# Decay-masked retention layer with gated output and routed LoRA feed-forward

A Trainium2 kernel in raw Bass, and a series of changes to it. Each change is traced through the code, then its result is given.

The kernel normalises 1024 tokens and transposes them into a float32r pair `xhi`, `xlo`. It then runs 32 heads as 16 groups of two heads, each group having four steps, one per head and batch. The sync engine streams weight chunks through five `raw` slots. The scalar engine makes most of the hi parts and the gpsimd engine the lo parts of the weights, while the tensor engine computes projections, scores, attention and output sums in eight PSUM banks and the vector engine applies the decay table, the other lo subtractions and the sums into `acc`. Group 0 is written out and groups 1 to 15 run in a `Fori` on each engine but sync, whose `Fori` covers all 16; a tail adds the base feed-forward and the top-2 LoRA experts. All ordering between engines comes from counted semaphores, whose wait values inside the groups are mostly expressions in `g` and `s`.

## The inputs

The reference program's inputs, by name, type and shape:

~~~text
L0_attn_hidden_states: float32 [2, 512, 512]
L0_attn_qkv_w: float32 [12288, 512]
L0_attn_out_w: float32 [512, 4096]
L0_attn_gate_w: float32 [4096, 512]
L0_attn_norm_w: float32 [4096]
L0_ffn_W_base: float32 [512, 512]
L0_ffn_b_base: float32 [512]
L0_ffn_W_router: float32 [8, 512]
L0_ffn_A: float32 [8, 16, 512]
L0_ffn_B: float32 [8, 512, 16]
~~~

## The kernel

This version passes the check below.

~~~python
from contextlib import ExitStack
import concourse.bass as bass
from concourse import mybir
F32 = mybir.dt.float32
F32R = mybir.dt.float32r
ALU = mybir.AluOpType
ACT = mybir.ActivationFunctionType
AX = mybir.AxisListType
P = 128
BATCH, SEQ, HID = 2, 512, 512
HEADS, D = 32, 128
KC = HID // P
TB = SEQ // P
NTB = BATCH * TB
GH = 2
GROUPS = HEADS // GH
STEPS = GH * BATCH
EXPERTS, RANK, TOP_K = 8, 16, 2
ER = EXPERTS * RANK
LORA_SCALING = 32 / RANK
EPS = 1e-5
V_AT = (1, 1 + TB)
PROJ = 3 * STEPS + NTB
PROJ0 = (0, 3 + TB, 2 * (3 + TB), 2 * (3 + TB) + 3)
SPLIT = TB - 1
P_LEN = tuple(SEQ - P * j for j in range(TB))
P_AT = tuple(sum(P_LEN[:j]) for j in range(TB))
P_COLS = sum(P_LEN[:SPLIT])
ORDER = (3, 0, 1, 2)
FIRST_CHUNKS = 5
CONSTS = 5
RAW_SLOTS = 5
GROUP_CHUNKS = 10
SLOPES = tuple(2.0 ** (-8.0 / HEADS * (h + 1)) * (1.0 - 1 / (32 - 1 + 1e-5) + 1e-5) for h in range(HEADS))
def at_least(eng, sem, value):
    if isinstance(value, int) and value <= 0:
        return
    eng.wait_ge(sem, value)
def build(nc, x, w_chunks, norm_w, a_router, b_base, slopes, out):
    x_tok = x.rearrange("b (t p) c -> p (b t) c", p=P)
    out_tok = out.rearrange("b (t p) c -> p (b t) c", p=P)
    ctx = ExitStack()
    with ctx:
        def sb(name, shape, dt=F32):
            return ctx.enter_context(nc.sbuf_tensor(name, shape, dt))
        def bank(name):
            return ctx.enter_context(nc.psum_tensor(name, [P, 512], F32))
        def sem(name):
            return ctx.enter_context(nc.semaphore(name))
        xhi = sb("xhi", [P, KC, BATCH * SEQ], F32R)
        xlo = sb("xlo", [P, KC, BATCH * SEQ], F32R)
        acc = sb("acc", [P, NTB, HID])
        decay = sb("decay", [P, HEADS, 2 * P])
        table = sb("table", [P, SEQ])
        raw = sb("raw", [P, RAW_SLOTS, 512])
        qkg_hi = [sb(f"qkg_hi{i}", [P, 3, KC * P], F32R) for i in range(GH)]
        qkg_lo = [sb(f"qkg_lo{i}", [P, 3, KC * P], F32R) for i in range(GH)]
        wv_hi = sb("wv_hi", [P, 2, 512], F32R)
        wv_lo = sb("wv_lo", [P, 2, 512], F32R)
        wo_hi = sb("wo_hi", [P, GH, HID], F32R)
        wo_lo = sb("wo_lo", [P, GH, HID], F32R)
        qf = sb("qf", [P, SEQ])
        kf = sb("kf", [P, SEQ])
        q_hi = sb("q_hi", [P, SEQ], F32R)
        q_lo = sb("q_lo", [P, SEQ], F32R)
        k_hi = sb("k_hi", [P, SPLIT * P], F32R)
        k_lo = sb("k_lo", [P, SPLIT * P], F32R)
        vf = [sb(f"vf{i}", [P, GH * D]) for i in range(SPLIT)]
        v_hi = [sb(f"v_hi{b}", [P, SPLIT, GH * D], F32R) for b in range(BATCH)]
        v_lo = [sb(f"v_lo{b}", [P, SPLIT, GH * D], F32R) for b in range(BATCH)]
        v_last = [sb(f"v_last{b}", [P, GH * D]) for b in range(BATCH)]
        pf = sb("pf", [P, sum(P_LEN)])
        p_hi = sb("p_hi", [P, P_COLS], F32R)
        p_lo = sb("p_lo", [P, P_COLS], F32R)
        tanh_g = sb("tanh_g", [P, SEQ])
        square = sb("square", [P, SEQ])
        gated = sb("gated", [P, SEQ])
        g_hi = [sb(f"g_hi{s}", [P, SEQ], F32R) for s in range(STEPS)]
        g_lo = [sb(f"g_lo{s}", [P, SEQ], F32R) for s in range(STEPS)]
        sum_sq = sb("sum_sq", [P, BATCH, SEQ])
        ident = sb("ident", [P, P])
        ones = sb("ones", [P, 1])
        slope = sb("slope", [P, HEADS])
        far = sb("far", [P, 2, HEADS])
        norm = sb("norm", [P, HEADS])
        half_norm = sb("half_norm", [P, HEADS])
        minus_half = sb("minus_half", [P, NTB])
        stats = sb("stats", [P, NTB, 6])
        mean_var = sb("mean_var", [P, NTB, 2])
        rs = sb("rs", [P, 4, NTB])
        diff = square[:, 0:2 * P]
        free = decay[:, :, :].rearrange("p h n -> p (h n)")
        taken = [0]
        def take(*shape):
            n = 1
            for d in shape:
                n *= d
            part = free[:, taken[0]:taken[0] + n]
            taken[0] += n
            if len(shape) == 1:
                return part
            names = "abc"[:len(shape)]
            sizes = {k: d for k, d in zip(names, shape)}
            return part.rearrange(f"p ({' '.join(names)}) -> p {' '.join(names)}", **sizes)
        x_again = take(NTB, HID)
        ar = take(KC, ER + EXPERTS)
        base_b = take(HID)
        h_keep = take(NTB, ER)
        sm = [take(NTB, EXPERTS) for _ in range(8)]
        sm1 = [take(NTB) for _ in range(8)]
        xf = [qf, kf, pf[:, 0:HID], pf[:, HID:2 * HID]]
        hw_hi = g_hi[0:2]
        hw_lo = g_lo[0:2]
        proj = [bank(f"proj{i}") for i in range(2)]
        score = [bank(f"score{i}") for i in range(3)]
        att = bank("att")
        outp = [bank(f"outp{i}") for i in range(2)]
        S = {j: score[i % 3][:, 0:P_LEN[j]] for i, j in enumerate(ORDER)}
        turn = [score[0], score[1], att, outp[0]]
        ffn = [proj[0], proj[1], score[2], outp[0], outp[1], att, score[0], score[1]]
        x_in = [sem(f"x_in{t}") for t in range(NTB)]
        slope_in = sem("slope_in")
        raw_in = [sem(f"raw_in{i}") for i in range(RAW_SLOTS)]
        norm_in = sem("norm_in")
        again_in = sem("again_in")
        consts = sem("consts")
        diff_made = sem("diff_made")
        decay_made = sem("decay_made")
        ln = sem("ln")
        pow_ready = sem("pow_ready")
        pow_done = sem("pow_done")
        xn_ready = sem("xn_ready")
        turned = sem("turned")
        xhi_done = sem("xhi_done")
        xlo_done = sem("xlo_done")
        acc_zero = sem("acc_zero")
        whi_done = sem("whi_done")
        wlo_done = sem("wlo_done")
        proj_ready = sem("proj_ready")
        proj_free = sem("proj_free")
        qhi_done = sem("qhi_done")
        qlo_done = sem("qlo_done")
        khi_done = sem("khi_done")
        klo_done = sem("klo_done")
        vhi_done = sem("vhi_done")
        vlo_done = sem("vlo_done")
        gate_done = sem("gate_done")
        table_done = sem("table_done")
        scores_ready = sem("scores_ready")
        masked = sem("masked")
        phi_done = sem("phi_done")
        plo_done = sem("plo_done")
        att_ready = sem("att_ready")
        gated_done = sem("gated_done")
        ghi_done = sem("ghi_done")
        glo_done = sem("glo_done")
        square_done = sem("square_done")
        summed = sem("summed")
        out_ready = sem("out_ready")
        acc_done = sem("acc_done")
        late_in = sem("late_in")
        xf_done = sem("xf_done")
        h_ready = sem("h_ready")
        h_read = sem("h_read")
        route = sem("route")
        route_act = sem("route_act")
        rms_ready = sem("rms_ready")
        hw_done = sem("hw_done")
        hw_turned = sem("hw_turned")
        hwhi_done = sem("hwhi_done")
        hwlo_done = sem("hwlo_done")
        xb_done = sem("xb_done")
        part_done = sem("part_done")
        ffn_ready = sem("ffn_ready")
        result_done = sem("result_done")
        stored = sem("stored")
        def chunk(kind, i, c):
            hi, lo = {"qkg": (qkg_hi[i], qkg_lo[i]), "v": (wv_hi, wv_lo), "o": (wo_hi, wo_lo)}[kind]
            return hi[:, c, :], lo[:, c, :]
        def first_weights():
            return [chunk("qkg", 0, 0), chunk("v", 0, 0), chunk("v", 0, 1), chunk("qkg", 0, 1), chunk("qkg", 0, 2)]
        def weights():
            return [chunk("qkg", 1, 0), chunk("qkg", 1, 1), chunk("qkg", 1, 2), chunk("o", 0, 0), chunk("o", 0, 1),
                    chunk("qkg", 0, 0), chunk("v", 0, 0), chunk("qkg", 0, 1), chunk("qkg", 0, 2), chunk("v", 0, 1)]
        CHUNKS_OF_STEP = (2, 2, 3, 3)
        def slot_bank(s, k):
            return (PROJ0[s] + k) % 2
        block = ctx.enter_context(nc.Block())
        @block.sync
        def _(sp):
            def load(q, slot):
                sp.dma_start(raw[:, slot, :], w_chunks[bass.ds(q, 1)].rearrange("a p n -> (a p) n")).then_inc(raw_in[slot], 16)
            for t in range(NTB):
                sp.dma_start(acc[:, t, :], x_tok[:, t, :]).then_inc(x_in[t], 16)
                if t == TB - 1:
                    load(0, 0)
            for q in range(1, FIRST_CHUNKS):
                load(q, q)
            with sp.Fori(0, GROUPS) as g:
                for c in range(GROUP_CHUNKS):
                    sp.wait_ge(wlo_done, GROUP_CHUNKS * g + c + 1)
                    load(GROUP_CHUNKS * g + FIRST_CHUNKS + c, c % RAW_SLOTS)
            sp.wait_ge(table_done, 3 * HEADS)
            sp.dma_start(ar, a_router).then_inc(late_in, 16)
            sp.dma_start(base_b, b_base.rearrange("(a h) -> a h", a=1).to_broadcast([P, HID])).then_inc(again_in, 16)
            sp.dma_start(x_again, x_tok).then_inc(again_in, 16)
            for t in range(NTB):
                sp.wait_ge(result_done, t + 1)
                sp.dma_start(out_tok[:, t, :], acc[:, t, :]).then_inc(stored, 16)
            sp.wait_ge(stored, 16 * NTB)
        @block.gpsimd
        def _(pool):
            pool.iota(diff, pattern=[[-1, 2 * P]], base=0, channel_multiplier=1,
                      allow_small_or_imprecise_dtypes=True).then_inc(diff_made, 1)
            pool.wait_ge(diff_made, 1)
            pool.affine_select(out=diff, in_=diff, compare_op=ALU.is_ge, fill=-1e6, base=0,
                               pattern=[[1, 2 * P]], channel_multiplier=-1).then_inc(diff_made, 1)
            pool.memset(ident[:], 0.0).then_inc(consts, 1)
            pool.wait_ge(consts, 1)
            pool.affine_select(out=ident[:], in_=ident[:], compare_op=ALU.not_equal, fill=1.0, base=0,
                               pattern=[[-1, P]], channel_multiplier=1).then_inc(consts, 1)
            pool.memset(minus_half[:], -0.5).then_inc(consts, 1)
            pool.memset(ones[:], 1.0).then_inc(consts, 1)
            pool.memset(sum_sq[:], 0.0).then_inc(consts, 1)
            def power(n, cols):
                pool.wait_ge(consts, 3)
                pool.wait_ge(pow_ready, n)
                pool.tensor_tensor(rs[:, 1, cols], rs[:, 0, cols], minus_half[:, cols], ALU.pow).then_inc(pow_done, 1)
            def split_lo(hi, lo, n, slot):
                pool.wait_ge(whi_done, n + 1)
                pool.tensor_tensor(lo, raw[:, slot, :], hi.bitcast(F32), ALU.subtract).then_inc(wlo_done, 1)
            first = first_weights()
            power(1, slice(0, TB))
            pool.wait_ge(raw_in[0], 16)
            pool.tensor_copy(first[0][0], raw[:, 0, :]).then_inc(whi_done, 1)
            for n, (hi, lo) in enumerate(first):
                split_lo(hi, lo, n, n)
                if n == 2:
                    power(2, slice(TB, NTB))
            pool.wait_ge(turned, NTB)
            pool.memset(acc[:], 0.0).then_inc(acc_zero, 1)
            def add_square(n, b):
                pool.wait_ge(square_done, n + 1)
                at_least(pool, summed, n)
                pool.tensor_tensor(sum_sq[:, b, :], sum_sq[:, b, :], square[:], ALU.add).then_inc(summed, 1)
            pool.wait_ge(consts, CONSTS)
            def group(g, first=False):
                chunks = weights()
                c = 0
                for s in range(STEPS):
                    n = STEPS * g + s
                    for i in range(CHUNKS_OF_STEP[s]):
                        if i == 1 and not (first and s == 0):
                            add_square(n - 1, (s - 1) % 2)
                        hi, lo = chunks[c]
                        split_lo(hi, lo, GROUP_CHUNKS * g + FIRST_CHUNKS + c, c % RAW_SLOTS)
                        c += 1
            group(0, first=True)
            with pool.Fori(1, GROUPS) as g:
                group(g)
            add_square(STEPS * GROUPS - 1, 1)
            pool.wait_ge(again_in, 32)
            for t in range(NTB):
                pool.tensor_tensor(x_again[:, t, :], x_again[:, t, :], base_b[:], ALU.add).then_inc(xb_done, 1)
            power(3, slice(0, NTB))
        @block.scalar
        def _(act):
            act.dma_start(slope[:], slopes.rearrange("(a h) -> a h", a=1).to_broadcast([P, HEADS])).then_inc(slope_in, 16)
            act.dma_start(norm[:], norm_w).then_inc(norm_in, 16)
            act.preload_act_table_set("exp_and_others")
            act.wait_ge(diff_made, 2)
            def decays(heads):
                for h in heads:
                    act.activation(decay[:, h, :], diff, ACT.Exp, scale=SLOPES[h]).then_inc(decay_made, 1)
            def transposed_hi(b):
                for t in range(b * TB, (b + 1) * TB):
                    act.wait_ge(turned, t + 1)
                    act.activation(xhi[:, :, t * P:(t + 1) * P], turn[t % 4][:, :].rearrange("p (c n) -> p c n", c=KC),
                                   ACT.Copy).then_inc(xhi_done, 1)
            def split_hi(hi, slot):
                act.activation(hi, raw[:, slot, :], ACT.Copy).then_inc(whi_done, 1)
            decays(range(20))
            transposed_hi(0)
            act.wait_ge(whi_done, 1)
            for n in range(1, FIRST_CHUNKS):
                act.wait_ge(raw_in[n], 16)
                split_hi(first_weights()[n][0], n)
                if n == 2:
                    decays(range(20, HEADS))
                    act.wait_ge(slope_in, 16)
                    for i in range(2):
                        act.activation(far[:, i, :], slope[:], ACT.Exp, scale=-float(P * (i + 1))).then_inc(decay_made, 1)
            act.preload_act_table_set("silu_and_others")
            def group(g, first=False):
                chunks = weights()
                c = 0
                for s in range(STEPS):
                    n = STEPS * g + s
                    h, b = s // 2, s % 2
                    slot = PROJ * g + PROJ0[s]
                    last = not (first and s == 0)
                    def weight():
                        nonlocal c
                        act.wait_ge(raw_in[c % RAW_SLOTS], 16 * (2 * g + 2 + c // RAW_SLOTS))
                        if c == 0:
                            at_least(act, proj_ready, PROJ * g)
                            if first:
                                act.wait_ge(wlo_done, FIRST_CHUNKS)
                        if c == 3:
                            at_least(act, out_ready, NTB * g)
                        if c == 5:
                            act.wait_ge(proj_ready, PROJ * g + PROJ0[2])
                        split_hi(chunks[c][0], c % RAW_SLOTS)
                        c += 1
                    act.wait_ge(proj_ready, slot + 1)
                    at_least(act, scores_ready, TB * n)
                    act.activation(qf[:], proj[slot_bank(s, 0)][:, :], ACT.Silu).then_inc(proj_free, 1)
                    if last:
                        weight()
                    act.wait_ge(proj_free, slot + 1)
                    act.activation(q_hi[:], qf[:], ACT.Copy).then_inc(qhi_done, 1)
                    if last:
                        act.wait_ge(att_ready, n)
                        at_least(act, summed, n - 1)
                        act.activation(square[:], att[:, :], ACT.Square).then_inc(square_done, 1)
                    if last:
                        weight()
                        act.wait_ge(gated_done, n)
                        if s == 1:
                            at_least(act, out_ready, NTB * g - TB)
                        if s == 2:
                            at_least(act, out_ready, NTB * g)
                        act.activation(g_hi[(s - 1) % STEPS][:], gated[:], ACT.Copy).then_inc(ghi_done, 1)
                    if s < BATCH:
                        at_least(act, att_ready, STEPS * g - 1 + s)
                        for t in range(TB + 1):
                            if t < TB:
                                act.wait_ge(proj_ready, slot + 2 + t)
                                if t < SPLIT:
                                    at_least(act, vlo_done, SPLIT * (BATCH * g + s - 1) + t + 1)
                                act.activation(vf[t][:] if t < SPLIT else v_last[s][:],
                                               proj[slot_bank(s, 1 + t)][:, 0:GH * D], ACT.Silu).then_inc(proj_free, 1)
                            if 1 <= t <= SPLIT:
                                act.wait_ge(proj_free, slot + 1 + t)
                                act.activation(v_hi[s][:, t - 1, :], vf[t - 1][:], ACT.Copy).then_inc(vhi_done, 1)
                    if not last:
                        weight()
                        weight()
                    k_slot = 1 + (TB if s < BATCH else 0)
                    act.wait_ge(proj_ready, slot + k_slot + 1)
                    act.activation(kf[:], proj[slot_bank(s, k_slot)][:, :], ACT.Silu).then_inc(proj_free, 1)
                    if CHUNKS_OF_STEP[s] == 3:
                        weight()
                    act.wait_ge(proj_free, slot + k_slot + 1)
                    act.activation(k_hi[:], kf[:, 0:SPLIT * P], ACT.Copy).then_inc(khi_done, 1)
                    if first and s == 0:
                        transposed_hi(1)
                    act.wait_ge(proj_ready, slot + k_slot + 2)
                    at_least(act, gated_done, n)
                    act.activation(tanh_g[:], proj[slot_bank(s, k_slot + 1)][:, :], ACT.Tanh,
                                   scale=0.5).then_inc(proj_free, 1)
                    for j in range(SPLIT):
                        act.wait_ge(masked, TB * n + ORDER.index(j) + 1)
                        cols = slice(P_AT[j], P_AT[j] + P_LEN[j])
                        act.activation(p_hi[:, cols], pf[:, cols], ACT.Copy).then_inc(phi_done, 1)
            group(0, first=True)
            with act.Fori(1, GROUPS) as g:
                group(g)
            N = STEPS * GROUPS
            act.wait_ge(att_ready, N)
            act.wait_ge(summed, N - 1)
            act.activation(square[:], att[:, :], ACT.Square).then_inc(square_done, 1)
            act.wait_ge(gated_done, N)
            act.activation(g_hi[STEPS - 1][:], gated[:], ACT.Copy).then_inc(ghi_done, 1)
            act.wait_ge(route, 2)
            act.activation(sm[2], sm[1], ACT.Exp).then_inc(route_act, 1)
            for t in range(2):
                act.wait_ge(hw_turned, t + 1)
                act.activation(hw_hi[t][:], score[t][:, :], ACT.Copy).then_inc(hwhi_done, 1)
        @block.vector
        def _(dve):
            done = [0]
            def link(ins):
                done[0] += 1
                ins.then_inc(ln, 1)
                dve.wait_ge(ln, done[0])
            def refine(k, cols):
                v, y, a, b = (rs[:, i, cols] for i in range(4))
                dve.wait_ge(pow_done, k)
                link(dve.tensor_tensor(a, y, y, ALU.mult))
                link(dve.tensor_tensor(b, a, v, ALU.mult))
                link(dve.tensor_scalar(a, b, -0.5, 1.5, ALU.mult, ALU.add))
                link(dve.tensor_tensor(y, y, a, ALU.mult))
            def statistics(b):
                for t in range(b * TB, (b + 1) * TB):
                    dve.wait_ge(x_in[t], 16)
                    dve.bn_stats(stats[:, t, :], acc[:, t, :]).then_inc(ln, 1)
                done[0] += TB
                dve.wait_ge(ln, done[0])
                for t in range(b * TB, (b + 1) * TB):
                    dve.bn_aggr(mean_var[:, t, :], stats[:, t, :]).then_inc(ln, 1)
                done[0] += TB
                dve.wait_ge(ln, done[0])
                cols = slice(b * TB, (b + 1) * TB)
                dve.tensor_scalar(rs[:, 0, cols], mean_var[:, cols, 1], EPS, None, ALU.add).then_inc(pow_ready, 1)
            def normalise(b):
                dve.wait_ge(pow_ready, b + 1)
                refine(b + 1, slice(b * TB, (b + 1) * TB))
                for t in range(b * TB, (b + 1) * TB):
                    dve.tensor_scalar(acc[:, t, :], acc[:, t, :], mean_var[:, t, 0:1], rs[:, 1, t:t + 1],
                                      ALU.subtract, ALU.mult).then_inc(xn_ready, 1)
            def transposed_lo(b):
                for t in range(b * TB, (b + 1) * TB):
                    dve.wait_ge(xhi_done, t + 1)
                    dve.tensor_tensor(xlo[:, :, t * P:(t + 1) * P],
                                      turn[t % 4][:, :].rearrange("p (c n) -> p c n", c=KC),
                                      xhi[:, :, t * P:(t + 1) * P].bitcast(F32), ALU.subtract).then_inc(xlo_done, 1)
            statistics(0)
            normalise(0)
            transposed_lo(0)
            statistics(1)
            normalise(1)
            dve.wait_ge(decay_made, HEADS + 2)
            dve.wait_ge(norm_in, 16)
            link(dve.tensor_scalar(half_norm[:], norm[:], 0.5, None, ALU.mult))
            def finish_att(g, s):
                n = STEPS * g + s
                dve.wait_ge(square_done, n + 1)
                dve.wait_ge(gate_done, n + 1)
                at_least(dve, glo_done, n)
                dve.tensor_tensor(gated[:], att[:, :], tanh_g[:], ALU.mult).then_inc(gated_done, 1)
            def gated_lo(g, s):
                n = STEPS * g + s
                dve.wait_ge(ghi_done, n + 1)
                dve.tensor_tensor(g_lo[s][:], gated[:], g_hi[s][:].bitcast(F32), ALU.subtract).then_inc(glo_done, 1)
            def add_out(o, b):
                for t in range(TB):
                    dve.wait_ge(out_ready, o + t + 1)
                    dve.tensor_tensor(acc[:, b * TB + t, :], acc[:, b * TB + t, :], outp[t % 2][:, :],
                                      ALU.add).then_inc(acc_done, 1)
            def group(g, first=False):
                for s in range(STEPS):
                    n = STEPS * g + s
                    h, b = s // 2, s % 2
                    if b == 0:
                        head = GH * g + h
                        at_least(dve, masked, TB * n)
                        dve.tensor_copy(table[:, 0:2 * P], decay[:, bass.ds(head, 1), :].rearrange("p a n -> p (a n)")).then_inc(table_done, 1)
                        for i in range(2):
                            dve.tensor_scalar(table[:, (2 + i) * P:(3 + i) * P],
                                              decay[:, bass.ds(head, 1), P:2 * P].rearrange("p a n -> p (a n)"),
                                              far[:, i, bass.ds(head, 1)], None, ALU.mult).then_inc(table_done, 1)
                    dve.wait_ge(qhi_done, n + 1)
                    dve.tensor_tensor(q_lo[:], qf[:], q_hi[:].bitcast(F32), ALU.subtract).then_inc(qlo_done, 1)
                    if not (first and s == 0):
                        gp, sp_ = (g, s - 1) if s else (g - 1, STEPS - 1)
                        finish_att(gp, sp_)
                        gated_lo(gp, sp_)
                    if s < BATCH:
                        for t in range(SPLIT):
                            dve.wait_ge(vhi_done, SPLIT * (BATCH * g + s) + t + 1)
                            dve.tensor_tensor(v_lo[s][:, t, :], vf[t][:], v_hi[s][:, t, :].bitcast(F32),
                                              ALU.subtract).then_inc(vlo_done, 1)
                    dve.wait_ge(khi_done, n + 1)
                    dve.tensor_tensor(k_lo[:], kf[:, 0:SPLIT * P], k_hi[:].bitcast(F32), ALU.subtract).then_inc(klo_done, 1)
                    if first and s == 0:
                        transposed_lo(1)
                    if first and s == 3:
                        dve.wait_ge(acc_zero, 1)
                    if s == 3:
                        add_out(NTB * g, 0)
                    if s == 0 and not first:
                        add_out(NTB * g - TB, 1)
                    if b == 0:
                        dve.wait_ge(table_done, 3 * (GH * g + h) + 3)
                    for i, j in enumerate(ORDER):
                        dve.wait_ge(scores_ready, TB * n + i + 1)
                        at_least(dve, plo_done, SPLIT * n)
                        dve.tensor_tensor(pf[:, P_AT[j]:P_AT[j] + P_LEN[j]], S[j], table[:, 0:P_LEN[j]],
                                          ALU.mult).then_inc(masked, 1)
                    for j in range(SPLIT):
                        dve.wait_ge(phi_done, SPLIT * n + j + 1)
                        cols = slice(P_AT[j], P_AT[j] + P_LEN[j])
                        dve.tensor_tensor(p_lo[:, cols], pf[:, cols], p_hi[:, cols].bitcast(F32),
                                          ALU.subtract).then_inc(plo_done, 1)
                    dve.wait_ge(proj_free, PROJ * g + PROJ0[s] + 3 + (TB if s < BATCH else 0))
                    dve.tensor_scalar(tanh_g[:], tanh_g[:], 1.0, half_norm[:, bass.ds(GH * g + h, 1)],
                                      ALU.add, ALU.mult).then_inc(gate_done, 1)
            group(0, first=True)
            with dve.Fori(1, GROUPS) as g:
                group(g)
            def make_xf(t):
                if t >= 4:
                    dve.wait_ge(h_ready, t - 3)
                dve.tensor_tensor(xf[t % 4][:, :].rearrange("p (c n) -> p c n", c=KC),
                                  xhi[:, :, t * P:(t + 1) * P].bitcast(F32),
                                  xlo[:, :, t * P:(t + 1) * P].bitcast(F32), ALU.add).then_inc(xf_done, 1)
            def read_h(t):
                dve.wait_ge(h_ready, t + 1)
                dve.tensor_copy(h_keep[:, t, :], score[t % 2][:, 0:ER]).then_inc(h_read, 1)
                dve.tensor_copy(sm[0][:, t, :], score[t % 2][:, ER:ER + EXPERTS]).then_inc(h_read, 1)
            dve.wait_ge(plo_done, SPLIT * STEPS * GROUPS)
            for t in range(3):
                make_xf(t)
            for t in range(NTB):
                read_h(t)
                if t + 3 < NTB:
                    make_xf(t + 3)
            dve.wait_ge(h_read, 2 * NTB)
            def experts(a):
                return a.unsqueeze(2).to_broadcast([P, NTB, EXPERTS])
            link(dve.tensor_reduce(sm1[0], sm[0], AX.X, ALU.max))
            dve.tensor_tensor(sm[1], sm[0], experts(sm1[0]), ALU.subtract).then_inc(route, 2)
            finish_att(GROUPS - 1, STEPS - 1)
            gated_lo(GROUPS - 1, STEPS - 1)
            dve.wait_ge(route_act, 1)
            link(dve.tensor_reduce(sm1[1], sm[2], AX.X, ALU.add))
            link(dve.reciprocal(sm1[2], sm1[1]))
            link(dve.tensor_tensor(sm[3], sm[2], experts(sm1[2]), ALU.mult))
            for e in range(EXPERTS):
                dve.memset(sm[4][:, :, e:e + 1], float(EXPERTS - e)).then_inc(ln, 1)
            done[0] += EXPERTS
            dve.wait_ge(ln, done[0])
            for k in range(TOP_K):
                left = 3 if k == 0 else 5
                if k == 0:
                    add_out(NTB * GROUPS - TB, 1)
                link(dve.tensor_reduce(sm1[3 + k], sm[left], AX.X, ALU.max))
                link(dve.tensor_tensor(sm[6], sm[left], experts(sm1[3 + k]), ALU.is_equal))
                link(dve.tensor_tensor(sm[6], sm[6], sm[4], ALU.mult))
                link(dve.tensor_reduce(sm1[5], sm[6], AX.X, ALU.max))
                link(dve.tensor_tensor(sm[6], sm[4], experts(sm1[5]), ALU.is_equal))
                if k == 0:
                    link(dve.scalar_tensor_tensor(out=sm[5], in0=sm[6], scalar=-4.0,
                                                  in1=sm[3], op0=ALU.mult, op1=ALU.add))
                    link(dve.tensor_copy(sm[7], sm[6]))
                else:
                    link(dve.tensor_tensor(sm[7], sm[7], sm[6], ALU.add))
            link(dve.tensor_tensor(sm1[5], sm1[3], sm1[4], ALU.add))
            link(dve.reciprocal(sm1[6], sm1[5]))
            link(dve.scalar_tensor_tensor(out=sm[6], in0=sm[3], scalar=LORA_SCALING,
                                          in1=sm[7], op0=ALU.mult, op1=ALU.mult))
            link(dve.tensor_tensor(sm[5], sm[6], experts(sm1[6]), ALU.mult))
            for t in range(NTB):
                hv = h_keep[:, t, :].rearrange("p (e r) -> p e r", e=EXPERTS)
                dve.tensor_tensor(hv, hv, sm[5][:, t, :].unsqueeze(2).to_broadcast([P, EXPERTS, RANK]),
                                  ALU.mult).then_inc(hw_done, 1)
            for t in range(2):
                dve.wait_ge(hwhi_done, t + 1)
                dve.tensor_tensor(hw_lo[t][:], score[t][:, :], hw_hi[t][:].bitcast(F32), ALU.subtract).then_inc(hwlo_done, 1)
            dve.wait_ge(rms_ready, 1)
            dve.tensor_scalar(rs[:, 0, :], att[:, 0:NTB], 1.0 / (HEADS * D), EPS, ALU.mult, ALU.add).then_inc(pow_ready, 1)
            dve.wait_ge(pow_ready, 3)
            refine(3, slice(0, NTB))
            dve.wait_ge(acc_done, NTB * GROUPS)
            def add_ffn(t):
                dve.wait_ge(part_done, t + 1)
                dve.wait_ge(ffn_ready, t + 1)
                dve.tensor_tensor(acc[:, t, :], ffn[t][:, :], acc[:, t, :], ALU.add).then_inc(result_done, 1)
            for t in range(NTB):
                dve.wait_ge(xb_done, t + 1)
                dve.scalar_tensor_tensor(out=acc[:, t, :], in0=acc[:, t, :], scalar=rs[:, 1, t:t + 1],
                                         in1=x_again[:, t, :], op0=ALU.mult, op1=ALU.add).then_inc(part_done, 1)
                if t >= 1:
                    add_ffn(t - 1)
            add_ffn(NTB - 1)
        @block.tensor
        def _(pe):
            def three(out_, a_hi, a_lo, b_hi, b_lo, start, stop):
                pe.matmul(out_, a_hi, b_hi, start=start, stop=False)
                pe.matmul(out_, a_hi, b_lo, start=False, stop=False)
                return pe.matmul(out_, a_lo, b_hi, start=False, stop=stop)
            def transposes(b):
                for t in range(b * TB, (b + 1) * TB):
                    pe.wait_ge(xn_ready, t + 1)
                    at_least(pe, xlo_done, t - 3)
                    for c in range(KC):
                        mm = pe.transpose(turn[t % 4][:, c * P:(c + 1) * P], acc[:, t, c * P:(c + 1) * P], ident[:])
                    mm.then_inc(turned, 1)
            def project(g, s, h, c, k):
                b = s % 2
                slot = PROJ * g + PROJ0[s] + k
                at_least(pe, proj_free, slot - 1)
                for kc in range(KC):
                    w = slice(kc * P, (kc + 1) * P)
                    x_ = slice(b * SEQ, (b + 1) * SEQ)
                    mm = three(proj[slot_bank(s, k)][:, :], qkg_hi[h][:, c, w], qkg_lo[h][:, c, w],
                               xhi[:, kc, x_], xlo[:, kc, x_], kc == 0, kc == KC - 1)
                mm.then_inc(proj_ready, 1)
            def project_v(g, s):
                for t in range(TB):
                    slot = PROJ * g + PROJ0[s] + 1 + t
                    at_least(pe, proj_free, slot - 1)
                    tok = slice((s * TB + t) * P, (s * TB + t + 1) * P)
                    for kc in range(KC):
                        w = slice((kc % 2) * 256, (kc % 2) * 256 + 256)
                        mm = three(proj[slot_bank(s, 1 + t)][:, 0:GH * D], xhi[:, kc, tok], xlo[:, kc, tok],
                                   wv_hi[:, kc // 2, w], wv_lo[:, kc // 2, w], kc == 0, kc == KC - 1)
                    mm.then_inc(proj_ready, 1)
            def attend(g, s):
                n = STEPS * g + s
                h, b = s // 2, s % 2
                pe.wait_ge(plo_done, SPLIT * (n + 1))
                at_least(pe, gated_done, n)
                e = slice(h * D, (h + 1) * D)
                for j in range(SPLIT):
                    cols = slice(P_AT[j], P_AT[j] + P_LEN[j])
                    three(att[:, j * P:SEQ], v_hi[b][:, j, e], v_lo[b][:, j, e], p_hi[:, cols], p_lo[:, cols],
                          j == 0, False)
                pe.matmul(att[:, SPLIT * P:SEQ], v_last[b][:, e], pf[:, P_AT[SPLIT]:P_AT[SPLIT] + P],
                          start=False, stop=True).then_inc(att_ready, 1)
            def output(o, b, g, last_step):
                pe.wait_ge(glo_done, STEPS * g + last_step + 1)
                pe.wait_ge(wlo_done, GROUP_CHUNKS * g + FIRST_CHUNKS + 5)
                for t in range(TB):
                    at_least(pe, acc_done, o + t - 1)
                    for h in range(GH):
                        s = h * BATCH + b
                        tok = slice(t * P, (t + 1) * P)
                        mm = three(outp[t % 2][:, :], g_hi[s][:, tok], g_lo[s][:, tok], wo_hi[:, h, :], wo_lo[:, h, :],
                                   h == 0, h == GH - 1)
                    mm.then_inc(out_ready, 1)
            def scores(g, s):
                n = STEPS * g + s
                pe.wait_ge(klo_done, n + 1)
                for i, j in enumerate(ORDER):
                    key = slice(j * P, (j + 1) * P)
                    if i == 3:
                        pe.wait_ge(masked, TB * n + 1)
                    if j == SPLIT:
                        mm = pe.matmul(S[j], kf[:, key], qf[:, key], start=True, stop=True)
                    else:
                        mm = three(S[j], k_hi[:, key], k_lo[:, key], q_hi[:, j * P:SEQ], q_lo[:, j * P:SEQ], True, True)
                    mm.then_inc(scores_ready, 1)
            def group(g, first=False):
                for s in range(STEPS):
                    h = s // 2
                    if s == 0:
                        pe.wait_ge(wlo_done, GROUP_CHUNKS * g + 1)
                    if s == 2:
                        pe.wait_ge(wlo_done, GROUP_CHUNKS * g + FIRST_CHUNKS + 3)
                    project(g, s, h, 0, 0)
                    if s:
                        attend(g, s - 1)
                    elif not first:
                        attend(g - 1, STEPS - 1)
                    k = 1
                    if s == 0:
                        pe.wait_ge(wlo_done, 3 if first else GROUP_CHUNKS * g + FIRST_CHUNKS)
                    if s < BATCH:
                        project_v(g, s)
                        k += TB
                    if first and s == 0:
                        pe.wait_ge(wlo_done, FIRST_CHUNKS)
                    project(g, s, h, 1, k)
                    if first and s == 0:
                        transposes(1)
                    project(g, s, h, 2, k + 1)
                    if s == 0 and not first:
                        output(NTB * g - TB, 1, g - 1, 3)
                    if s == 3:
                        output(NTB * g, 0, g, 2)
                    if first and s == 0:
                        pe.wait_ge(xlo_done, NTB)
                    scores(g, s)
            pe.wait_ge(consts, CONSTS)
            transposes(0)
            pe.wait_ge(xlo_done, TB)
            group(0, first=True)
            with pe.Fori(1, GROUPS) as g:
                group(g)
            def base(t):
                tok = slice(t * P, (t + 1) * P)
                for kc in range(KC):
                    w_hi, w_lo = (qkg_hi[0][:, kc, :], qkg_lo[0][:, kc, :]) if kc < 3 else (wv_hi[:, 0, :], wv_lo[:, 0, :])
                    three(ffn[t][:, :], xhi[:, kc, tok], xlo[:, kc, tok], w_hi, w_lo, kc == 0, False)
            def expert(t):
                tok = slice((t % TB) * P, (t % TB + 1) * P)
                mm = three(ffn[t][:, :], hw_hi[t // TB][:, tok], hw_lo[t // TB][:, tok], wv_hi[:, 1, :],
                           wv_lo[:, 1, :], False, True)
                mm.then_inc(ffn_ready, 1)
            pe.wait_ge(wlo_done, GROUP_CHUNKS * GROUPS + FIRST_CHUNKS)
            pe.wait_ge(proj_free, PROJ * GROUPS)
            base(0)
            base(1)
            pe.wait_ge(late_in, 16)
            for t in range(NTB):
                pe.wait_ge(xf_done, t + 1)
                if t >= 2:
                    pe.wait_ge(h_read, 2 * (t - 1))
                for kc in range(KC):
                    mm = pe.matmul(score[t % 2][:, 0:ER + EXPERTS], xf[t % 4][:, kc * P:(kc + 1) * P], ar[:, kc, :],
                                   start=kc == 0, stop=kc == KC - 1)
                mm.then_inc(h_ready, 1)
            attend(GROUPS - 1, STEPS - 1)
            base(2)
            output(NTB * GROUPS - TB, 1, GROUPS - 1, 3)
            pe.wait_ge(gated_done, STEPS * GROUPS)
            pe.wait_ge(summed, STEPS * GROUPS)
            for t in range(NTB):
                mm = pe.matmul(att[:, t:t + 1], sum_sq[:, t // TB, (t % TB) * P:(t % TB + 1) * P], ones[:],
                               start=True, stop=True)
            mm.then_inc(rms_ready, 1)
            pe.wait_ge(acc_done, NTB * GROUPS)
            base(3)
            for t in range(NTB):
                pe.wait_ge(hw_done, t + 1)
                mm = pe.transpose(score[t // TB][:, (t % TB) * P:(t % TB + 1) * P], h_keep[:, t, :], ident[:])
                if t % TB == TB - 1:
                    mm.then_inc(hw_turned, 1)
            base(4)
            pe.wait_ge(hwlo_done, 2)
            for t in range(5):
                expert(t)
            pe.wait_ge(pow_ready, 3)
            for t in range(5, NTB):
                base(t)
                expert(t)
def kernel(L0_attn_hidden_states, L0_attn_qkv_w, L0_attn_out_w, L0_attn_gate_w, L0_attn_norm_w,
           L0_ffn_W_base, L0_ffn_b_base, L0_ffn_W_router, L0_ffn_A, L0_ffn_B):
    import numpy as np
    import concourse.bacc as bacc
    from concourse import mybir as mb
    from concourse.bass_utils import run_bass_kernel_spmd
    def rows(w):
        return np.asarray(w).T.reshape(KC, P, -1).transpose(1, 0, 2)
    qkv = np.asarray(L0_attn_qkv_w).reshape(HEADS, 3, D, KC, P)
    gate = np.asarray(L0_attn_gate_w).reshape(HEADS, 1, D, KC, P)
    qkg = np.concatenate([qkv[:, 0:2], gate], axis=1).transpose(0, 4, 1, 3, 2).reshape(HEADS, P, 3, KC * P)
    v = qkv[:, 2].reshape(GROUPS, GH, D, KC, P).transpose(0, 4, 3, 1, 2).reshape(GROUPS, P, 2, 512)
    o = np.asarray(L0_attn_out_w).T.reshape(HEADS, D, HID)
    base = rows(L0_ffn_W_base)
    b_t = np.asarray(L0_ffn_B).transpose(0, 2, 1).reshape(ER, HID)
    chunks = [qkg[0, :, 0], v[0, :, 0], v[0, :, 1], qkg[0, :, 1], qkg[0, :, 2]]
    for g in range(GROUPS):
        h = GH * g
        chunks += [qkg[h + 1, :, 0], qkg[h + 1, :, 1], qkg[h + 1, :, 2], o[h], o[h + 1]]
        if g < GROUPS - 1:
            chunks += [qkg[h + 2, :, 0], v[g + 1, :, 0], qkg[h + 2, :, 1], qkg[h + 2, :, 2], v[g + 1, :, 1]]
        else:
            chunks += [base[:, 0], base[:, 3], base[:, 1], base[:, 2], b_t]
    a_r = np.concatenate([rows(np.asarray(L0_ffn_A).reshape(ER, HID)), rows(L0_ffn_W_router)], axis=2)
    ins = {
        "x": np.asarray(L0_attn_hidden_states), "w_chunks": np.stack(chunks),
        "norm_w": np.asarray(L0_attn_norm_w).reshape(HEADS, D).T, "a_router": a_r,
        "b_base": np.asarray(L0_ffn_b_base), "slopes": np.array(SLOPES, np.float32),
    }
    nc = bacc.Bacc("TRN2", target_bir_lowering=False, num_devices=1)
    arrays = {n: np.ascontiguousarray(a) for n, a in ins.items()}
    args = [nc.dram_tensor(n, a.shape, mb.dt.from_np(a.dtype), kind="ExternalInput").ap() for n, a in arrays.items()]
    args.append(nc.dram_tensor("out", (BATCH, SEQ, HID), F32, kind="ExternalOutput").ap())
    build(nc, *args)
    r = run_bass_kernel_spmd(nc, [arrays], core_ids=[0])
    return r.results[0]["out"]
~~~

## The check

Each version is built for the chip and then run in the instruction-level simulator with its race detector on. The run must end, and the outputs must be finite and agree with the reference within bounds. A version can fail by a data race (a PSUM bank conflict among them), a semaphore race, a deadlock, NaN or inf, wrong values, a read of memory that it has not written, or a refusal by the build. The simulator fills memory that was never written with NaN and refuses most reads of bytes that still belong to an earlier tile.

## Change 1, to the kernel above

~~~diff
--- before.py
+++ after.py
@@ -304,8 +304,6 @@
                         act.wait_ge(raw_in[c % RAW_SLOTS], 16 * (2 * g + 2 + c // RAW_SLOTS))
                         if c == 0:
                             at_least(act, proj_ready, PROJ * g)
-                            if first:
-                                act.wait_ge(wlo_done, FIRST_CHUNKS)
                         if c == 3:
                             at_least(act, out_ready, NTB * g)
                         if c == 5:
@@ -315,16 +313,15 @@
                     act.wait_ge(proj_ready, slot + 1)
                     at_least(act, scores_ready, TB * n)
                     act.activation(qf[:], proj[slot_bank(s, 0)][:, :], ACT.Silu).then_inc(proj_free, 1)
-                    if last:
-                        weight()
+                    weight()
                     act.wait_ge(proj_free, slot + 1)
                     act.activation(q_hi[:], qf[:], ACT.Copy).then_inc(qhi_done, 1)
                     if last:
                         act.wait_ge(att_ready, n)
                         at_least(act, summed, n - 1)
                         act.activation(square[:], att[:, :], ACT.Square).then_inc(square_done, 1)
+                    weight()
                     if last:
-                        weight()
                         act.wait_ge(gated_done, n)
                         if s == 1:
                             at_least(act, out_ready, NTB * g - TB)
@@ -343,9 +340,6 @@
                             if 1 <= t <= SPLIT:
                                 act.wait_ge(proj_free, slot + 1 + t)
                                 act.activation(v_hi[s][:, t - 1, :], vf[t - 1][:], ACT.Copy).then_inc(vhi_done, 1)
-                    if not last:
-                        weight()
-                        weight()
                     k_slot = 1 + (TB if s < BATCH else 0)
                     act.wait_ge(proj_ready, slot + k_slot + 1)
                     act.activation(kf[:], proj[slot_bank(s, k_slot)][:, :], ACT.Silu).then_inc(proj_free, 1)
~~~

The first step's two weight() calls in the scalar engine's group move up to the positions used by later steps, and the wait on wlo_done for FIRST_CHUNKS is dropped. Two things are to be checked: whether raw_in[0] and raw_in[1] can reach 32 without anything the scalar engine does after those calls, and whether the remaining waits order each split_hi after its raw slot's refill.

In the first group `weight()` waits for `raw_in[0]` at 16 * (0 + 2 + 0) = 32 when `c == 0`, and for `raw_in[1]` at 32 when `c == 1`. The sync engine issues those refills at `wlo_done` 1 and 2. These counts come from the gpsimd engine's first two `split_lo`, which need `whi_done` 1 and 2: gpsimd's own `tensor_copy`, then the scalar engine's `split_hi` for n = 1, in the loop before `group(0, first=True)`. The `power` call ahead of them needs only gpsimd's own `consts` 3 and `statistics(0)`. Both counts therefore arrive while the scalar engine is parked.

A refill of slot 0 or 1 is issued only after a `split_lo` that depends on `raw_in` at 16, so a slot's two loads are never in flight together. The Trainium skill's "DMA: Bandwidth & Descriptors" takes a transfer as landed at its full 16, so 32 means the refill is in place. Calls `c` = 2 to 4 also test 32, and 5 to 9 test 48. The first two calls write `qkg_hi[1]`, which no earlier line touches, so the dropped wait protected nothing more.

Verdict: it passes the check.

Result: the version passed the check.

## Change 2, to the kernel above

~~~diff
--- before.py
+++ after.py
@@ -561,9 +561,10 @@
                 dve.wait_ge(xb_done, t + 1)
                 dve.scalar_tensor_tensor(out=acc[:, t, :], in0=acc[:, t, :], scalar=rs[:, 1, t:t + 1],
                                          in1=x_again[:, t, :], op0=ALU.mult, op1=ALU.add).then_inc(part_done, 1)
-                if t >= 1:
-                    add_ffn(t - 1)
-            add_ffn(NTB - 1)
+            for t in range(NTB):
+                dve.wait_ge(part_done, t + 1)
+                dve.wait_ge(ffn_ready, t + 1)
+                dve.tensor_tensor(acc[:, t, :], ffn[t][:, :], acc[:, t, :], ALU.add).then_inc(result_done, 1)
         @block.tensor
         def _(pe):
             def three(out_, a_hi, a_lo, b_hi, b_lo, start, stop):
@@ -709,12 +710,11 @@
                 if t % TB == TB - 1:
                     mm.then_inc(hw_turned, 1)
             base(4)
-            pe.wait_ge(hwlo_done, 2)
-            for t in range(5):
-                expert(t)
-            pe.wait_ge(pow_ready, 3)
-            for t in range(5, NTB):
-                base(t)
+            for t in range(NTB):
+                pe.wait_ge(hwlo_done, t // TB + 1)
+                if t >= 5:
+                    pe.wait_ge(result_done, t - 4)
+                    base(t)
                 expert(t)
 def kernel(L0_attn_hidden_states, L0_attn_qkv_w, L0_attn_out_w, L0_attn_gate_w, L0_attn_norm_w,
            L0_ffn_W_base, L0_ffn_b_base, L0_ffn_W_router, L0_ffn_A, L0_ffn_B):
~~~

The vector engine finishes all part_done sums before a separate loop adds ffn, and the tensor engine's final loop waits on hwlo_done per half and result_done instead of pow_ready. Two things are to be checked: whether base(5) to base(7) write att, score[0] and score[1] only after their last readers, and whether the ffn_ready and result_done waits can always advance each other.

`ffn[5]`, `ffn[6]` and `ffn[7]` are `att`, `score[0]` and `score[1]`. The last reader of `att` is the `tensor_scalar` into `rs[:, 0, :]`, which lifts `pow_ready` from 2 to 3. `dve.wait_ge(pow_ready, 3)` follows it, and every `result_done` increment stands after that wait. `base(5)` waits for `result_done` at 1, so the sums have been read. The two score banks are last read by the copies into `hw_hi` and the subtractions into `hw_lo`. Each subtraction waits for its `hwhi_done`, and from t = 4 the tensor engine requires `hwlo_done` at 4 // 4 + 1 = 2, the full count, so both readers are done before `base(6)` and `base(7)`.

For t = 0 to 4 the tensor loop has no `result_done` wait, so five `expert(t)` calls bring `ffn_ready` to 5. The later waits ask for `result_done` 1, 2 and 3, whose adds need, besides `part_done`, only `ffn_ready` 1, 2 and 3. The `part_done` loop ahead of them waits on `xb_done` from gpsimd alone. Experts 5 to 7 then supply counts 6 to 8, and the circle never closes.

Verdict: it passes the check.

Result: the version passed the check.

## Change 3, on top of change 2

~~~diff
--- before.py
+++ after.py
@@ -117,7 +117,7 @@
         outp = [bank(f"outp{i}") for i in range(2)]
         S = {j: score[i % 3][:, 0:P_LEN[j]] for i, j in enumerate(ORDER)}
         turn = [score[0], score[1], att, outp[0]]
-        ffn = [proj[0], proj[1], score[2], outp[0], outp[1], att, score[0], score[1]]
+        ffn = [proj[0], proj[1], score[2], outp[0], outp[1], proj[0], proj[1], score[2]]
         x_in = [sem(f"x_in{t}") for t in range(NTB)]
         slope_in = sem("slope_in")
         raw_in = [sem(f"raw_in{i}") for i in range(RAW_SLOTS)]
@@ -279,14 +279,14 @@
                                    ACT.Copy).then_inc(xhi_done, 1)
             def split_hi(hi, slot):
                 act.activation(hi, raw[:, slot, :], ACT.Copy).then_inc(whi_done, 1)
-            decays(range(20))
+            decays(range(26))
             transposed_hi(0)
             act.wait_ge(whi_done, 1)
             for n in range(1, FIRST_CHUNKS):
                 act.wait_ge(raw_in[n], 16)
                 split_hi(first_weights()[n][0], n)
                 if n == 2:
-                    decays(range(20, HEADS))
+                    decays(range(26, HEADS))
                     act.wait_ge(slope_in, 16)
                     for i in range(2):
                         act.activation(far[:, i, :], slope[:], ACT.Exp, scale=-float(P * (i + 1))).then_inc(decay_made, 1)
@@ -315,16 +315,15 @@
                     act.wait_ge(proj_ready, slot + 1)
                     at_least(act, scores_ready, TB * n)
                     act.activation(qf[:], proj[slot_bank(s, 0)][:, :], ACT.Silu).then_inc(proj_free, 1)
-                    if last:
-                        weight()
+                    weight()
                     act.wait_ge(proj_free, slot + 1)
                     act.activation(q_hi[:], qf[:], ACT.Copy).then_inc(qhi_done, 1)
                     if last:
                         act.wait_ge(att_ready, n)
                         at_least(act, summed, n - 1)
                         act.activation(square[:], att[:, :], ACT.Square).then_inc(square_done, 1)
+                    weight()
                     if last:
-                        weight()
                         act.wait_ge(gated_done, n)
                         if s == 1:
                             at_least(act, out_ready, NTB * g - TB)
@@ -343,9 +342,6 @@
                             if 1 <= t <= SPLIT:
                                 act.wait_ge(proj_free, slot + 1 + t)
                                 act.activation(v_hi[s][:, t - 1, :], vf[t - 1][:], ACT.Copy).then_inc(vhi_done, 1)
-                    if not last:
-                        weight()
-                        weight()
                     k_slot = 1 + (TB if s < BATCH else 0)
                     act.wait_ge(proj_ready, slot + k_slot + 1)
                     act.activation(kf[:], proj[slot_bank(s, k_slot)][:, :], ACT.Silu).then_inc(proj_free, 1)
@@ -523,14 +519,13 @@
             dve.wait_ge(ln, done[0])
             for k in range(TOP_K):
                 left = 3 if k == 0 else 5
-                if k == 0:
-                    add_out(NTB * GROUPS - TB, 1)
                 link(dve.tensor_reduce(sm1[3 + k], sm[left], AX.X, ALU.max))
                 link(dve.tensor_tensor(sm[6], sm[left], experts(sm1[3 + k]), ALU.is_equal))
                 link(dve.tensor_tensor(sm[6], sm[6], sm[4], ALU.mult))
                 link(dve.tensor_reduce(sm1[5], sm[6], AX.X, ALU.max))
                 link(dve.tensor_tensor(sm[6], sm[4], experts(sm1[5]), ALU.is_equal))
                 if k == 0:
+                    add_out(NTB * GROUPS - TB, 1)
                     link(dve.scalar_tensor_tensor(out=sm[5], in0=sm[6], scalar=-4.0,
                                                   in1=sm[3], op0=ALU.mult, op1=ALU.add))
                     link(dve.tensor_copy(sm[7], sm[6]))
@@ -553,10 +548,6 @@
             dve.wait_ge(pow_ready, 3)
             refine(3, slice(0, NTB))
             dve.wait_ge(acc_done, NTB * GROUPS)
-            def add_ffn(t):
-                dve.wait_ge(part_done, t + 1)
-                dve.wait_ge(ffn_ready, t + 1)
-                dve.tensor_tensor(acc[:, t, :], ffn[t][:, :], acc[:, t, :], ALU.add).then_inc(result_done, 1)
             for t in range(NTB):
                 dve.wait_ge(xb_done, t + 1)
                 dve.scalar_tensor_tensor(out=acc[:, t, :], in0=acc[:, t, :], scalar=rs[:, 1, t:t + 1],
~~~

The last three ffn entries reuse proj[0], proj[1] and score[2], while decays, weight() calls and add_out are reordered and the uncalled add_ffn is removed. Two things are to be checked: whether result_done at t - 4 orders each reused bank's second base(t) after its first result is read, and whether the earlier weight() wait on wlo_done is reached without later scalar-engine work.

Entries 5, 6 and 7 of `ffn` now share banks with entries 0, 1 and 2. The tensor engine waits for `result_done` at 1, 2 and 3 before those three `base(t)`. The counter rises once per add that reads `ffn[t][:, :]`, in order of t, and the Trainium skill's "PSUM — Partial Sum Buffer" states that the VectorE queue is strict FIFO. Counts 1, 2 and 3 therefore mean that `proj[0]`, `proj[1]` and `score[2]` have been read. Experts 0 to 4 come earlier and give `ffn_ready` 5, so those adds can run.

The `wlo_done` wait asks for 5. Its five `split_lo` need `whi_done` 5: one gpsimd copy and four `split_hi` issued before the group. The `power` call after the third needs `pow_ready` 2, hence `transposed_lo(0)` and `transposed_hi(0)`, also before the group. The decays still total 26 + 6 + 2 = 34, which is `HEADS + 2`.

The moved `add_out` waits for `out_ready` 125 to 128. The last `output` needs `glo_done` 64, raised earlier by `gated_lo`, and `acc_done` 123 to 126, of which 124 exist already and this `add_out` supplies the rest.

Verdict: it passes the check.

Result: the version passed the check.

## Change 4, to the kernel above

~~~diff
--- before.py
+++ after.py
@@ -601,6 +601,8 @@
                 n = STEPS * g + s
                 h, b = s // 2, s % 2
                 pe.wait_ge(plo_done, SPLIT * (n + 1))
+                if h == 0:
+                    pe.wait_ge(vlo_done, SPLIT * (BATCH * g + b + 1))
                 at_least(pe, gated_done, n)
                 e = slice(h * D, (h + 1) * D)
                 for j in range(SPLIT):
@@ -644,6 +646,8 @@
                         attend(g, s - 1)
                     elif not first:
                         attend(g - 1, STEPS - 1)
+                    else:
+                        transposes(1)
                     k = 1
                     if s == 0:
                         pe.wait_ge(wlo_done, 3 if first else GROUP_CHUNKS * g + FIRST_CHUNKS)
@@ -652,9 +656,9 @@
                         k += TB
                     if first and s == 0:
                         pe.wait_ge(wlo_done, FIRST_CHUNKS)
+                    if first and s == 1:
+                        pe.wait_ge(xlo_done, NTB)
                     project(g, s, h, 1, k)
-                    if first and s == 0:
-                        transposes(1)
                     project(g, s, h, 2, k + 1)
                     if s == 0 and not first:
                         output(NTB * g - TB, 1, g - 1, 3)
~~~

transposes(1) moves ahead of the first project_v, attend gains a vlo_done wait for h == 0, and an xlo_done wait is added in step 1. Two things are to be checked: whether every wait inside the moved transposes(1) is met without later tensor-engine work, and whether all batch-1 reads of xhi and xlo, including step 1's first project, follow xlo_done reaching NTB.

Inside `transposes(1)` t runs from 4 to 7, so the waits are `xn_ready` 5 to 8 and `xlo_done` 1 to 4. The tensor engine already waited for `xlo_done` at `TB` = 4 before the group. `xn_ready` 8 comes from `normalise(1)`, which needs `pow_done` 2. The gpsimd engine gives that after three `split_lo`, which need `whi_done` 3 from its own copy and two `split_hi` issued before the scalar engine's group. Of the tensor engine's counts, the scalar engine has by then waited only for `turned` up to 4, from `transposes(0)`. No later tensor work is involved.

Step 0 reads columns 0 to 511 of `xhi` and `xlo` in `project`, and token blocks 0 to 3 in `project_v`, all batch 0. The line `pe.wait_ge(xlo_done, NTB)` before `scores(g, s)` in step 0 remains, and step 1's first `project` follows it on the same engine. Count 8 includes `transposed_lo(1)`, each part of which waits for its `xhi_done`. The new step 1 wait is already met.

The new wait in `attend` asks for 3 * (2g + b + 1), exactly the three `vlo_done` increments per batch. The vector engine issues those before the step's `plo_done`.

Verdict: it passes the check.

Result: the version passed the check.

## Change 5, on top of change 3

~~~diff
--- before.py
+++ after.py
@@ -117,7 +117,7 @@
         outp = [bank(f"outp{i}") for i in range(2)]
         S = {j: score[i % 3][:, 0:P_LEN[j]] for i, j in enumerate(ORDER)}
         turn = [score[0], score[1], att, outp[0]]
-        ffn = [proj[0], proj[1], score[2], outp[0], outp[1], proj[0], proj[1], score[2]]
+        ffn = [proj[0], proj[1], score[2], outp[0], outp[1], att, score[0], score[1]]
         x_in = [sem(f"x_in{t}") for t in range(NTB)]
         slope_in = sem("slope_in")
         raw_in = [sem(f"raw_in{i}") for i in range(RAW_SLOTS)]
~~~

The last three ffn entries change from proj[0], proj[1] and score[2] to att, score[0] and score[1]. Two things are to be checked: whether result_done reaching 1 places base(5) after the vector engine's read of the rms sums in att, and whether the reads of score[0] and score[1] for hw_hi and hw_lo are complete before base(6) and base(7).

`base(5)` now starts a new sum in `att`. Before the rms matmuls write there, the tensor engine waits for `gated_done` and `summed` at 64, which closes the gate product and the square. The rms sums have one reader, the `tensor_scalar` into `rs[:, 0, :]` that raises `pow_ready` to 3. The vector engine then executes `dve.wait_ge(pow_ready, 3)`, `refine(3, ...)` and the whole `part_done` loop before any add raises `result_done`. The wait for `result_done` at 5 - 4 = 1 therefore places `base(5)` after the read. Experts 0 to 4 have been issued by then, so `ffn_ready` reaches 5 and the adds behind counts 1 to 3 can run.

`score[0]` and `score[1]` hold the transposes of the routed `h_keep`. `hw_hi[t]` is copied from `score[t]`, raising `hwhi_done`, and the subtraction into `hw_lo[t]` waits for that count, reads `score[t]` and raises `hwlo_done`. Only two such increments exist. From t = 4 the tensor loop requires `hwlo_done` at 2, so both copies and both subtractions are finished before `base(6)` and `base(7)` overwrite the banks.

Verdict: it passes the check.

Result: the version passed the check.
